# Four attention layers, three feed-forward layers and a routed top-two expert layer

A Trainium2 kernel in raw Bass, and a series of changes to it. Each change is traced through the code, then its result is given.

The kernel keeps the activations of eight items in `x_sb` and sends them through nine layers, numbered A0 to F3. `PLAN` overlaps the layers, all but MOE, by fixed offsets, and `walk` issues each engine's `stages` lists step by step in four slots, taking the layers of a step in turns. TensorE writes projections, scores, transposes and sums into eight PSUM banks; ScalarE and VectorE move them to SBUF, mostly to halves chosen by `it.k` or `g % 2`, GpSimd does the inverse roots, most masks and the indirect transfers, and the sync queue does the loads and stores. Order across engines comes mostly from `Event` counts: `wait` awaits a producer's count for an item, and TensorE's `claim` awaits the evacuation of the bank's previous occupant, found by `before_in_bank` and the `emptied` table.

## The inputs

The reference program's inputs, by name, type and shape:

~~~text
x: float32 [8, 128, 128]
ctx_1024: float32 [8, 128, 128]
_lenS2: int32 [8]
mask_BxSxS2_bf0: bool [8, 128, 128]
mask_BxSxS2_ik0: int32 [8, 128, 128]
g_xattn: float32 [4]
g_ffn: float32 [4]
L0_xattn_Wq: float32 [16, 64, 128]
L0_xattn_Wk: float32 [16, 64, 128]
L0_xattn_Wv: float32 [16, 64, 128]
L0_xattn_Wo: float32 [128, 1024]
L0_ffn_w_gate: float32 [512, 128]
L0_ffn_w_up: float32 [512, 128]
L0_ffn_w_down: float32 [128, 512]
L1_xattn_w_q: float32 [128, 128]
L1_xattn_w_k: float32 [128, 128]
L1_xattn_w_v: float32 [128, 128]
L1_xattn_w_o: float32 [128, 128]
L1_xattn_b_o: float32 [128]
L1_ffn_Wg: float32 [128, 8]
L1_ffn_W1: float32 [8, 128, 512]
L1_ffn_b1: float32 [8, 512]
L1_ffn_W2: float32 [8, 512, 128]
L1_ffn_b2: float32 [8, 128]
L2_xattn_W: float32 [128, 128]
L2_xattn_b: float32 [128]
L2_ffn_W_fc: float32 [512, 128]
L2_ffn_ln_w: float32 [512]
L2_ffn_ln_b: float32 [512]
L2_ffn_W_proj: float32 [128, 512]
L3_xattn_w_q: float32 [128, 128]
L3_xattn_b_q: float32 [128]
L3_xattn_w_k: float32 [128, 128]
L3_xattn_b_k: float32 [128]
L3_xattn_w_v: float32 [128, 128]
L3_xattn_b_v: float32 [128]
L3_xattn_w_o: float32 [128, 128]
L3_xattn_b_o: float32 [128]
L3_ffn_norm1_w: float32 [128]
L3_ffn_w1: float32 [512, 128]
L3_ffn_act_scale: float32 [1]
L3_ffn_act_bias: float32 [1]
L3_ffn_norm2_w: float32 [512]
L3_ffn_w2: float32 [128, 512]
~~~

## The kernel

This version passes the check below. Parts that the changes do not touch are left out, as marked.

~~~python
from contextlib import ExitStack
import concourse.bass as bass
from concourse import mybir
F32 = mybir.dt.float32
BF16 = mybir.dt.bfloat16
I32 = mybir.dt.int32
U8 = mybir.dt.uint8
U32 = mybir.dt.uint32
ALU = mybir.AluOpType
ACT = mybir.ActivationFunctionType
AX = mybir.AxisListType
P = 128
B = 8
N = B * P
H = 16
DK0 = 64
DK = P // H
GH = 4
G = H // GH
QW = 32
VW0 = DK0 + 1
F = 512
FT = F // P
NE = 8
TOPK = 2
CAP = -(-N * TOPK * 105 // (NE * 100))
SC = 3
SP_ = -(-CAP // SC)
SLOT = SC * SP_
REGION = N
NEG = -1e30
MAGIC = 1.5 * 2 ** 23
LN_EPS = 1e-5
RMS_EPS = 1e-8
VROW = GH * (P + DK)
STATS = 6
SLOTS = 4
PACK_FIRST = dict(ctxT=N, wkT_1=P, wkT_3=P, wvT_13=2 * P, ident=P, ones=P, causal=P, hmask=GH, bk_3=GH, bq_3=1, gates=8,
                  sumsel=P, x=N)
PACK_ATT0 = dict(wkT_0=H * DK0, wqT_0=H * DK0, wvT_0=H * DK0, woT_0=H * DK0)
PACK_REST = dict(kiota=P, utri=P, eiota=NE, piota=1, act_sb=2, lnw_2=FT, wg=NE, lnb_2=FT,
                 wqT_1=P, woT_1=P, wqT_3=P, woT_3=P, woT_2=P, bo_1=P, bo_2=P, bo_3=P, bv_3=1)
PACK_FFN = dict(gateT=F, upT=F, downT=F, fcT=F, projT=F, w1T=F, w2T=F, nw1=P, nw2=F)
PACK_CTX = dict(ctx=N, b2bc=NE * P)
PACKS = [PACK_FIRST, PACK_ATT0, PACK_REST, PACK_FFN, PACK_CTX]
EXPERT = F + FT + F
TERNARY = ["gateT", "upT", "downT", "fcT", "projT", "w1T", "w2T"]
class Item:
    def __init__(self, b, rep):
        self.b, self.rep, self.k = b, rep, rep % 2
    def back(self, n):
        return Item(self.b - n, self.rep - n) if self.rep - n >= 0 else None
class Event:
    def __init__(self, sem, per, base):
        self.sem, self.per, self.base = sem, per, base
    def at(self, item, j=None):
        return self.per * item.b + (self.base + (self.per if j is None else j))
def steps_of(offsets):
    last = max(at + B + LAG[n] for n, at in offsets.items())
    return [("steps", [(n, t - at) for n, at in offsets.items() if 0 <= t - at < B + LAG[n]]) for t in range(last)]
# ... lines 61 to 68 left out
def walk(eng, plan, stages, before={}, after={}, run=lambda layer, fn, it, *args: fn(it, *args)):
    def stage(layer, s, loop, lag, fn, *args):
        rep = s - lag
        if 0 <= rep < B:
            held = run(layer, fn, Item(rep if loop is None else 2 * loop + rep, rep), *args)
            if held is None:
                yield
            else:
                yield from held
    def slot(layer, s, entries, loop=None):
        for entry in entries:
            if entry is None:
                yield
                continue
            for_turns = entry if isinstance(entry, list) else [entry]
            yield from turns(*[stage(layer, s, loop, *e) for e in for_turns])
    def single(layer, s, loop=None):
        for n in range(SLOTS):
            for _ in slot(layer, s, stages[layer][n], loop):
                pass
    for what in plan:
        if what[0] == "steps":
            for at in what[1]:
                before.get(at, lambda: None)()
            for n in range(SLOTS):
                for _ in turns(*[slot(layer, s, stages[layer][n]) for layer, s in what[1] if layer in stages]):
                    pass
            for at in what[1]:
                after.get(at, lambda: None)()
        elif what[1] in stages:
            _, layer, first, passes = what
            if eng is None:
                for s in range(first, first + 2 * passes):
                    single(layer, s)
            else:
                with eng.Fori(0, passes) as i:
                    for s in range(first, first + 2):
                        single(layer, s, i)
RED_DONE = len(TERNARY) + 9
EXPERT_BUFS = 5
A0, F0, A1, ROUTE, MOE, A2, F2, A3, F3 = range(9)
LAG = [2, 2, 3, 1, 2, 3, 2, 3, 2]
KIND = ["att", "ffn", "att", "route", "moe", "att", "ffn", "att", "ffn"]
SIDE = [0, 1, 0, 1, None, 0, 1, 0, 1]
PLAN = (steps_of({F0: 4, A0: 0, A1: 8, ROUTE: 12})
        + [("steps", [(MOE, s)]) for s in range(NE + 2)]
        + steps_of({A2: 0, F2: 4, A3: 8, F3: 12}))
def build(nc, packs, mask0_d, mask1_d, lens_d, experts_d, xrows_d, yrows_d, out_d):
    with ExitStack() as ctx:
        def sb(name, shape, dt=F32):
            return ctx.enter_context(nc.sbuf_tensor(name, shape, dt))
        def sem(name):
            return ctx.enter_context(nc.semaphore(name))
        shared = {}
        def events(layer, **per):
            out = {}
            for name, n in per.items():
                key = f"{KIND[layer]}_{name}"
                s, base = shared.get(key) or (sem(key), 0)
                out[name] = Event(s, n, base)
                shared[key] = s, base + n * B
            return out
# ... lines 131 to 214 left out
        bank = [ctx.enter_context(nc.psum_tensor(f"bank{i}", [P, 512], F32)) for i in range(8)]
        S_BANK, T_BANK, O_BANK, R_BANK = (0, 1), (2, 3), (4, 5), (6, 7)
# ... lines 217 to 234 left out
        wsum_dve = sem("wsum_dve")
        wsum_pe = sem("wsum_pe")
        fold_dve = sem("fold_dve")
        fold_pe = sem("fold_pe")
        crow_clear = sem("crow_clear")
        act_b_ready = sem("act_b_ready")
        route_dve = sem("route_dve")
        route_act = sem("route_act")
        att = dict(ln=2, rs=3, xt=1, xt_sb=1, scores=G, max=G, probs=H, probsT=G, probsT_sb=G, pv=G, y=1, resid=1)
        ffn = dict(ln=2, xt=1, xt_sb=1, ht=1, ht_sb=1, y=1, resid=1)
        E = {
            A0: events(A0, **att, kps=2, k_sb=2, qps=2, q_sb=2, vps=2, v_sb=2, norm=2 * G, ot=2, ot_sb=2),
            F0: events(F0, **ffn, rs=2, gate=1, up=1, tanh=1, quant=8, hid=8),
            A1: events(A1, **att, q=1, q_sb=G, v=1, v_sb=1, norm=2),
            ROUTE: events(ROUTE, ln=2, rs=3, xt=1, xt_sb=1, logits=1, lg=4, before=1, places=1, row=2),
            MOE: events(MOE, xt=1, xt_sb=1, h=FT, gelu=FT, y=1, y_sb=2),
            A2: events(A2, sum=2, ln=2, rs=3, xt=1, xt_sb=1, scores=1, max=1, probs=1, probsT=1, probsT_sb=1, pv=1,
                       norm=2, ot=1, ot_sb=1, y=1, resid=1),
            F2: events(F2, **ffn, rs=3, up=1, gelu=1, hid=3, rs_hid=2),
            A3: events(A3, **att, q=1, q_sb=G, v=1, v_sb=1, norm=2),
            F3: events(F3, **ffn, rs=2, quant=7, up=1, relu=1, square=1, sumsq=1, rh=2, hq=7),
        }
        emptied = {
            (A0, "xt"): ("xt_sb", 1), (A0, "k0"): ("k_sb", 1), (A0, "k1"): ("k_sb", 2), (A0, "q0"): ("q_sb", 1),
            (A0, "q1"): ("q_sb", 2), (A0, "v0"): ("v_sb", 1), (A0, "v1"): ("v_sb", 2), (A0, "ot0"): ("ot_sb", 1),
            (A0, "ot1"): ("ot_sb", 2), (A0, "y"): ("resid", 1),
            (A2, "xt"): ("xt_sb", 1), (A2, "s"): ("probs", 1), (A2, "t"): ("probsT_sb", 1), (A2, "pv"): ("norm", 2),
            (A2, "ot"): ("ot_sb", 1), (A2, "y"): ("resid", 1),
            (F0, "xt"): ("xt_sb", 1), (F0, "gate"): ("hid", 1), (F0, "up"): ("hid", 2), (F0, "ht"): ("ht_sb", 1),
            (F0, "y"): ("resid", 1),
            (F3, "xt"): ("xt_sb", 1), (F3, "up"): ("relu", 1), (F3, "ht"): ("ht_sb", 1), (F3, "y"): ("resid", 1),
            (F2, "xt"): ("xt_sb", 1), (F2, "up"): ("gelu", 1), (F2, "ht"): ("ht_sb", 1), (F2, "y"): ("resid", 1),
            (ROUTE, "xt"): ("xt_sb", 1), (ROUTE, "lg"): ("lg", 2), (ROUTE, "places"): ("row", 1),
# ... lines 268 to 281 left out
        def wait(eng, layer, name, item, j=None):
            if item is not None:
                ev = E[layer][name]
                eng.wait_ge(ev.sem, ev.at(item, j))
# ... lines 286 to 289 left out
        PREVIOUS = {A1: A0, A2: A1, F2: ROUTE, A3: A2}
        BEFORE = {F0: A0, A1: F0, ROUTE: A1, A2: ROUTE, F2: A2, A3: F2, F3: A3}
        block = ctx.enter_context(nc.Block())
        @block.sync
        def _(sp):
            cut = sum(PACK_FIRST.values()) - N
            sp.dma_start(packed[0][:, 0:cut], packs[0][:, 0:cut]).then_inc(loaded[0], 16)
            sp.dma_start(packed[0][:, cut:], packs[0][:, cut:]).then_inc(loaded[5], 16)
            sp.dma_start(mask0_u8[:, :, :], mask0_d).then_inc(mask0_loaded, 16)
            sp.dma_start(packed[1][:, :], packs[1]).then_inc(loaded[1], 16)
            sp.dma_start(packed[2][:, :], packs[2]).then_inc(loaded[2], 16)
            sp.dma_start(packed[3][:, :], packs[3]).then_inc(loaded[3], 16)
            sp.dma_start(mask1_i32[:, :, :], mask1_d).then_inc(mask1_loaded, 16)
            sp.dma_start(lens_i[:, :], lens_d).then_inc(lens_loaded, 16)
            sp.dma_start(packed[4][:, :], packs[4]).then_inc(loaded[4], 16)
            def load_expert(e):
                sp.dma_start(expert[e % EXPERT_BUFS], experts_d[e]).then_inc(expert_loaded[e], 16)
            sp.wait_ge(rows_clear, 1)
            xrows = xrows_d.rearrange("(e r) d -> e r d", e=NE)
            yrows = yrows_d.rearrange("(e r) d -> e r d", e=NE)
            sp.dma_start(xrows[:, 0:SLOT, :].rearrange("e (p c) d -> p e (c d)", c=SC), x_in[0:SP_, :, :]).then_inc(rows_zeroed, 16)
            for e in range(0, NE, 4):
                dropped = yrows[e:e + 4, CAP:REGION, :].rearrange("e r d -> e (r d)").rearrange("e (p n) -> p e n", p=P)
                sp.dma_start(dropped, moe_rows[:, 0:4 * (REGION - CAP)].rearrange("p (e n) -> p e n", e=4)).then_inc(rows_zeroed, 16)
            for e in range(2):
                load_expert(e)
            wait(sp, A0, "y", Item(B - 1, B - 1))
            for e in range(2, EXPERT_BUFS):
                load_expert(e)
            sp.wait_ge(rows_zeroed, 48)
            sp.wait_ge(scattered, 16 * TOPK * B)
            for e in range(NE):
                sp.dma_start(x_in[0:SP_, e, :], xrows[e, 0:SLOT, :].rearrange("(p c) d -> p (c d)", c=SC)
                             ).then_inc(x_loaded[e], 16)
            for e in range(NE):
                wait(sp, MOE, "y_sb", Item(e, e))
                sp.dma_start(yrows[e, 0:SLOT, :].rearrange("(p c) d -> p (c d)", c=SC), y_out[0:SP_, e % 2, :]
                             ).then_inc(y_stored[e % 2], 16)
                if e + EXPERT_BUFS < NE:
                    wait(sp, MOE, "y", Item(e, e))
                    load_expert(e + EXPERT_BUFS)
            wait(sp, F3, "resid", Item(B - 1, B - 1))
            sp.dma_start(out_d, col["x"]).then_inc(stored, 16)
            sp.wait_ge(stored, 16)
        @block.gpsimd
        def _(pool):
            pool.memset(minus_half, -0.5).then_inc(pool_const, 1)
            for k in range(2):
                pool.memset(va0[:, k, :, DK0:VW0], 1.0).then_inc(cleared, 1)
            pool.memset(qz[:, :, :, :], 0.0).then_inc(cleared, 1)
            pool.memset(vz[:, :, :], 0.0).then_inc(cleared, 1)
            pool.memset(moe_rows[:, :], 0.0).then_inc(rows_clear, 1)
            pool.wait_ge(loaded[0], 16)
            pool.tensor_copy(identb[:, :], ident).then_inc(pool_const, 1)
            pool.tensor_copy(onesb[:, :], ones).then_inc(pool_const, 1)
            def masks():
                pool.wait_ge(loaded[2], 16)
                pool.tensor_copy(utrib[:, :], col["utri"]).then_inc(pool_const, 1)
                pool.wait_ge(mask1_loaded, 16)
                pool.tensor_scalar(neg1[:, :, :], mask1_i32[:, :, :], 0.0, NEG, ALU.is_equal, ALU.mult).then_inc(pool_const, 1)
                pool.wait_ge(lens_loaded, 16)
                pool.tensor_copy(lens_f[:, :], lens_i[:, :]).then_inc(pool_const, 1)
                pool.wait_ge(pool_const, 6)
                pool.tensor_scalar(qneg[:, :], lens_f[:, :], col["piota"], NEG, ALU.is_le, ALU.mult).then_inc(pool_const, 1)
                pool.wait_ge(pool_const, 7)
                for b in range(B):
                    pool.tensor_scalar(neg2[:, b, :], col["kiota"], lens_f[:, b:b + 1], qneg[:, b:b + 1], ALU.is_ge,
                                       ALU.mult).then_inc(pool_const, 1)
            def inverse_root(out, var, scale, eps, ev, it, at):
                pool.tensor_scalar(out, var, scale, eps, ALU.mult, ALU.add).then_inc(ev.sem, 1)
                pool.wait_ge(ev.sem, ev.at(it, at))
                pool.tensor_tensor(out, out, minus_half, ALU.pow).then_inc(ev.sem, 1)
            def rs(it, layer):
                z, k = SIDE[layer], it.k
                ev = E[layer]["rs"]
                wait(pool, layer, "ln", it)
                if it.rep == 0 and layer == A0:
                    pool.wait_ge(pool_const, 1)
                scale, eps = (1.0 + RMS_EPS, RMS_EPS * LN_EPS) if layer == F3 else (1.0, LN_EPS)
                inverse_root(rstd[z][:, k, 0:1], mv[z][:, k, 1:2], scale, eps, ev, it, 1)
                if layer in (F0, F3):
                    return
                if it.rep >= 2:
                    wait(pool, layer, "xt", it.back(2))
                elif layer in PREVIOUS:
                    wait(pool, PREVIOUS[layer], "xt", Item(B - 2 + k, B - 2 + k))
                pool.wait_ge(ev.sem, ev.at(it, 2))
                out = xn_all[:, it.b, :] if layer == ROUTE else xn[z][:, k, :]
                pool.tensor_scalar(out, x_sb[:, it.b, :], mv[z][:, k, 0:1], rstd[z][:, k, 0:1], ALU.subtract, ALU.mult).then_inc(ev.sem, 1)
            def rs_hid(it):
                wait(pool, F2, "hid", it, 2)
                inverse_root(rstd[1][:, it.k, 1:2], mv_h[:, it.k, 1:2], 1.0, LN_EPS, E[F2]["rs_hid"], it, 1)
            def rms_hid(it):
                wait(pool, F3, "sumsq", it)
                inverse_root(hs[:, it.k, 4:5], hs[:, it.k, 0:1], 1.0, RMS_EPS, E[F3]["rh"], it, 1)
            def scatter(it):
                wait(pool, ROUTE, "row", it)
                if it.rep == 0:
                    pool.wait_ge(rows_zeroed, 48)
# ... lines 389 to 391 left out
            def fetch(b):
                for j in range(TOPK):
                    pool.indirect_dma_start(y_got[:, b, j, :], None, yrows_d,
                                            bass.IndirectOffsetOnAxis(ap=row_of[:, b, j:j + 1], axis=0)
                                            ).then_inc(y_fetched[b], 16)
            def first_fetches():
                for k in range(2):
                    pool.wait_ge(y_stored[k], 16 * (NE // 2))
                fetch(0)
                fetch(1)
            def fetch_ahead(it):
                if it.rep + 2 < B:
                    fetch(it.rep + 2)
# ... lines 405 to 416 left out
        def _(act):
            def evac(dst, src, layer, name, **kw):
                act.activation(dst, src, ACT.Identity if kw else ACT.Copy, **kw).then_inc(E[layer][name].sem, 1)
            def xt_sb(it, layer):
                wait(act, layer, "xt", it)
                kw = dict(scale=float(P) ** -0.5) if layer == A2 else {}
                evac(xnT[SIDE[layer]][:, it.k, :], bank[R_BANK[0]][:, 0:P], layer, "xt_sb", **kw)
            def exps(it, layer, g):
                wait(act, layer, "max", it, g + 1)
                if g >= 2 or it.rep >= 1:
                    wait(act, layer, "probsT", it, g - 1)
                elif layer == A1:
                    wait(act, A0, "probsT", Item(B - 1, B - 1), g + 3)
                elif layer == A3:
                    wait(act, A2, "probsT", Item(B - 2 + g, B - 2 + g))
                for j in range(GH):
                    act.activation(prob[:, g % 2, P * j:P * j + P], bank[S_BANK[g % 2]][:, P * j:P * j + P], ACT.Exp,
                                   bias=mx[:, g % 2, j:j + 1]).then_inc(E[layer]["probs"].sem, 1)
            def probsT_sb(it, layer, g):
                wait(act, layer, "probsT", it, g + 1)
                evac(probT[:, g % 2, :], bank[T_BANK[g % 2]][:, :], layer, "probsT_sb")
            def k_sb(it, c):
                wait(act, A0, "kps", it, c + 1)
                evac(k0[:, it.k, 512 * c:512 * c + 512], bank[R_BANK[0]][:, :], A0, "k_sb")
            def q_sb0(it, c):
                wait(act, A0, "qps", it, c + 1)
                evac(qT[:, it.k, 512 * c:512 * c + 512], bank[R_BANK[1]][:, :], A0, "q_sb", scale=float(DK0) ** -0.5)
            def q_sb(it, layer):
                wait(act, layer, "q", it)
                for g in range(G):
                    rows = slice(32 * g, 32 * g + 32)
                    kw = dict(bias=col["bq_3"][rows]) if layer == A3 else {}
                    evac(qz[rows, it.k, g, :], bank[R_BANK[1]][rows, 0:P], layer, "q_sb", **kw)
            def v_sb(it, layer):
                wait(act, layer, "v", it)
                wait(act, layer, "pv", it.back(2))
                into = vz[:, it.k, :].rearrange("p (g n) -> p g n", g=G)[:, :, 0:P].rearrange("p g (j n) -> p g j n", j=GH)[:, :, :, 0:DK]
                evac(into, bank[R_BANK[0]][:, 0:P].rearrange("p (g j d) -> p g j d", g=G, j=GH), layer, "v_sb")
            def ot_sb(it, layer):
                wait(act, layer, "ot", it)
                evac(oT[:, it.k, 0:P], bank[R_BANK[0]][:, 0:P], layer, "ot_sb")
            def exps2(it):
                wait(act, A2, "scores", it)
                wait(act, A2, "max", it)
                act.activation(prob[:, it.k, 0:P], bank[S_BANK[it.k]][:, 0:P], ACT.Exp, bias=mx[:, it.k, 0:1],
                               accum_out=rden[:, it.k, 1:2]).then_inc(E[A2]["probs"].sem, 1)
            def probsT_sb2(it):
                wait(act, A2, "probsT", it)
                evac(probT[:, it.k, 0:P], bank[O_BANK[1 - it.k]][:, 0:P], A2, "probsT_sb")
            def xq_sb(it, layer):
                wait(act, layer, "xt", it)
                evac(xqT[:, it.k, :], bank[R_BANK[0]][:, 0:P], layer, "xt_sb", bias=minus_magic)
            def hq_sb(it, layer):
                wait(act, layer, "ht", it)
                evac(hqT[:, it.k, :], bank[bank_of_ht[layer]][:, :], layer, "ht_sb", bias=minus_magic)
            def tanh_gate(it):
                wait(act, F0, "gate", it)
                wait(act, F0, "quant", it, 7)
                wait(act, F0, "hid", it.back(2), 1)
                act.activation(sg[:, it.k, :], bank[T_BANK[0]][:, :], ACT.Tanh, scale=qs[:, it.k, 3:4]
                               ).then_inc(E[F0]["tanh"].sem, 1)
            def relu3(it):
                k = it.k
                wait(act, F3, "up", it)
                wait(act, F3, "quant", it)
                act.activation(sg[:, k, :], bank[bank_of_up[F3]][:, :], ACT.Relu, scale=qs[:, k, 3:4]
                               ).then_inc(E[F3]["relu"].sem, 1)
            def sumsq3(it):
                k = it.k
                wait(act, F3, "square", it)
                wait(act, F3, "rh", it.back(2))
                act.activation(sg[:, k, :], hid[:, k, :], ACT.Square, bias=act_b, scale=float(F) ** -0.5, accum_out=hs[:, k, 0:1]
                               ).then_inc(E[F3]["sumsq"].sem, 1)
            def gelu2(it):
                wait(act, F2, "up", it)
                act.activation(hid[:, it.k, :], bank[bank_of_up[F2]][:, :], ACT.Gelu).then_inc(E[F2]["gelu"].sem, 1)
            def hT_sb2(it):
                wait(act, F2, "ht", it)
                evac(hid2[:, it.k, :], bank[bank_of_ht[F2]][:, :], F2, "ht_sb")
            def gelu_e(it):
                wait(act, MOE, "y", it.back(2))
                for t in range(FT):
                    wait(act, MOE, "h", it, t + 1)
                    act.activation(hT[:, it.k, t, :], bank[t][:, 0:SLOT], ACT.Gelu_apprx_tanh,
                                   bias=expert[it.b % EXPERT_BUFS][:, F + t:F + t + 1]).then_inc(E[MOE]["gelu"].sem, 1)
            def k4_sb(n, c):
                act.wait_ge(k4_pe, 2 * n + c + 1)
                for j in range(GH):
                    kw = dict(bias=bk_s[:, j:j + 1]) if n else {}
                    act.activation(kz4[:, 4 * c:4 * c + 4, j, :], bank[K4_BANK[n][c]][:, :].rearrange("p (b t) -> p b t", b=4),
                                   ACT.Identity, scale=col["hmask"][:, j:j + 1], **kw).then_inc(k4_act, 1)
            def prepare():
                act.wait_ge(loaded[0], 16)
                act.activation(tanh_g[:, :], col["gates"], ACT.Tanh).then_inc(gates_ready, 1)
                k4_sb(0, 0)
            def route_exp():
                act.wait_ge(route_dve, 1)
                act.activation(w_tok[:, :, :], w_tok[:, :, :], ACT.Exp).then_inc(route_act, 1)
            def attention(layer):
                return [
                    [(2, exps, layer, 3), (2, probsT_sb, layer, 2)],
                    [(1, exps, layer, 0), (2, probsT_sb, layer, 3)],
                    [(1, exps, layer, 1), (1, probsT_sb, layer, 0), (0, xt_sb, layer)],
                    [(1, exps, layer, 2), (1, probsT_sb, layer, 1), (0, q_sb, layer), (0, v_sb, layer)]]
            stages = {
                A0: [[(1, exps, A0, 0), (2, probsT_sb, A0, 3), (0, k_sb, 0)],
                     [(1, exps, A0, 1), (1, probsT_sb, A0, 0), (0, k_sb, 1), (0, xt_sb, A0)],
                     [(1, exps, A0, 2), (1, probsT_sb, A0, 1), (0, q_sb0, 0)],
                     [(1, exps, A0, 3), (1, probsT_sb, A0, 2), (0, q_sb0, 1)]],
                F0: [[], [], [None, None, (0, xq_sb, F0), (1, hq_sb, F0)], [None, None, (0, tanh_gate)]],
                A1: attention(A1),
                ROUTE: [[], [], [(0, xt_sb, ROUTE)], []],
                MOE: [[(1, gelu_e)], [], [], []],
                A2: [[(1, xt_sb, A2), (2, exps2)], [], [(3, ot_sb, A2), (2, probsT_sb2)], []],
                F2: [[], [(1, gelu2), (2, hT_sb2)], [], [(0, xt_sb, F2)]],
                A3: attention(A3),
                F3: [[(1, relu3)], [(1, sumsq3), None, (2, hq_sb, F3)], [], [None, None, (0, xq_sb, F3)]],
            }
            act.wait_ge(prep_dve, 1)
            act.wait_ge(cleared, 4)
            prepare()
            walk(act, PLAN, stages, before={(MOE, 0): route_exp}, after={(ROUTE, B): lambda: k4_sb(1, 0)})
        @block.tensor
        def _(pe):
            def before_in_bank(layer, piece, b):
                mine = bank_of(layer, piece, b)
                here = order.index((layer, piece, b))
                return next((p for p in reversed(order[:here]) if bank_of(*p) == mine), None)
            def claim(it, layer, piece):
# ... lines 546 to 578 left out
            def xt(it, layer):
                if layer in (F0, F3):
                    wait(pe, layer, "quant", it, 6)
                else:
                    wait(pe, layer, "rs", it)
                claim(it, layer, "xt")
                src = xn_all[:, it.b, :] if layer == ROUTE else (xm if layer in (F0, F3) else xn[SIDE[layer]])[:, it.k, :]
                pe.transpose(bank[R_BANK[0]][:, 0:P], src, ident).then_inc(E[layer]["xt"].sem, 1)
            def mask_scores(it, layer, g):
                claim(it, layer, f"s{g}")
                if it.rep == 0 and g == 0:
                    if layer == A0:
                        pe.wait_ge(prep_dve, 2)
                    pe.wait_ge(pool_const, 3 if layer == A0 else 5)
                pe.matmul(bank[S_BANK[g % 2]][:, :].rearrange("p (h t) -> p h t", h=GH), identb[:, :],
                          (neg0 if layer == A0 else neg1)[:, bass.ds(it.b, 1), :].to_broadcast([P, GH, P]), start=True, stop=False)
            def scores0(it, c):
                for a in range(2):
                    mask_scores(it, A0, 2 * c + a)
                wait(pe, A0, "q_sb", it, 1 + c)
                wait(pe, A0, "k_sb", it, 1 + c)
                for i in range(GH):
                    t = slice(P * (GH * c + i), P * (GH * c + i) + P)
                    for a in range(2):
# ... lines 603 to 605 left out
                        if i == GH - 1:
                            mm_.then_inc(E[A0]["scores"].sem, 1)
            def scores(it, layer, g):
                if layer == A1:
                    mask_scores(it, layer, g)
                else:
                    claim(it, layer, f"s{g}")
                wait(pe, layer, "q_sb", it, g + 1)
                if it.rep == 0 and g == 0:
                    pe.wait_ge(k4_act, 4 if layer == A1 else 8)
# ... lines 616 to 678 left out
            def q(it, layer):
                wait(pe, layer, "xt_sb", it)
                claim(it, layer, "q")
                pe.matmul(bank[R_BANK[1]][:, 0:P], col["wqT_1" if layer == A1 else "wqT_3"], xnT[0][:, it.k, :],
                          start=True, stop=True).then_inc(E[layer]["q"].sem, 1)
# ... lines 684 to 688 left out
            def ot2(it):
                wait(pe, A2, "norm", it)
                claim(it, A2, "ot")
                pe.transpose(bank[R_BANK[0]][:, 0:P], o_n[:, it.k, 0:P], ident).then_inc(E[A2]["ot"].sem, 1)
# ... lines 693 to 711 left out
            def probsT2(it):
                wait(pe, A2, "probs", it)
                claim(it, A2, "t")
                pe.transpose(bank[O_BANK[1 - it.k]][:, 0:P], prob[:, it.k, 0:P], ident).then_inc(E[A2]["probsT"].sem, 1)
# ... lines 716 to 735 left out
            def y_ffn(it, layer, w):
# ... lines 737 to 745 left out
                mm_.then_inc(E[layer]["y"].sem, 1)
            def logits(it):
                wait(pe, ROUTE, "xt_sb", it)
                claim(it, ROUTE, "lg")
                pe.matmul(bank[T_BANK[1]][:, 0:NE], xnT[1][:, it.k, :], col["wg"], start=True, stop=True
                          ).then_inc(E[ROUTE]["logits"].sem, 1)
            def xt_e(it):
                pe.wait_ge(x_loaded[it.b], 16)
                claim(it, MOE, "xt")
                for c in range(SC):
                    mm_ = pe.transpose(bank[R_BANK[0]][:, SP_ * c:SP_ * c + SP_], x_in[0:SP_, it.b, P * c:P * c + P],
                                       ident[0:SP_, 0:SP_])
                mm_.then_inc(E[MOE]["xt"].sem, 1)
            def hidden(it, piece):
                t = int(piece[1])
                claim(it, MOE, piece)
                if t == 0:
                    pe.wait_ge(expert_loaded[it.b], 16)
                    wait(pe, MOE, "xt_sb", it)
                pe.matmul(bank[t][:, 0:SLOT], expert[it.b % EXPERT_BUFS][:, P * t:P * t + P], xeT[:, it.k, :],
                          start=True, stop=True).then_inc(E[MOE]["h"].sem, 1)
            def down(it):
                claim(it, MOE, "y")
                wait(pe, MOE, "gelu", it)
                w = expert[it.b % EXPERT_BUFS]
                for c in range(SC):
                    for t in range(FT):
                        mm_ = pe.matmul(bank[O_BANK[it.k]][0:SP_, P * c:P * c + P], hT[:, it.k, t, SP_ * c:SP_ * c + SP_],
                                        w[:, F + FT + P * t:F + FT + P * t + P], start=(t == 0), stop=(t == FT - 1))
                mm_.then_inc(E[MOE]["y"].sem, 1)
            def k4(n, c):
                pe.matmul(bank[K4_BANK[n][c]][:, :], col["wkT_3" if n else "wkT_1"],
                          ctxT[:, 4 * c:4 * c + 4, :].rearrange("p b t -> p (b t)"), start=True, stop=True).then_inc(k4_pe, 1)
            def keys3():
                wait(pe, A1, "resid", Item(B - 1, B - 1))
                k4(1, 0)
                wait(pe, A1, "norm", Item(B - 1, B - 1))
                k4(1, 1)
            def prepare():
                pe.wait_ge(loaded[0], 16)
                for c in range(2):
                    k4(0, c)
                pe.wait_ge(loaded[1], 16)
            def banks_free():
                pe.wait_ge(k4_act, 4)
                pe.wait_ge(k4_dve, 4)
            def weight_sums():
                pe.wait_ge(wsum_dve, len(TERNARY))
                wait(pe, A0, "v_sb", Item(2, 2))
                pe.matmul(bank[R_BANK[0]][:, 0:len(TERNARY)], ones, asum[:, :], start=True, stop=True).then_inc(wsum_pe, 1)
                pe.wait_ge(wsum_dve, len(TERNARY) + 1)
            def places(it):
                claim(it, ROUTE, "places")
                wait(pe, ROUTE, "lg", it)
                wait(pe, ROUTE, "before", it)
                out = bank[R_BANK[0]][:, 0:NE]
                pe.matmul(out, utrib[:, :], chosen[:, it.b, :], start=True, stop=False)
                pe.matmul(out, onesb[:, :], before_b[:, it.b, :], start=False, stop=True).then_inc(E[ROUTE]["places"].sem, 1)
            def fold():
                pe.wait_ge(tern_dve, 3 * len(TERNARY))
                wait(pe, ROUTE, "row", Item(B - 1, B - 1))
                for t in range(FT):
                    pe.matmul(bank[R_BANK[1]][0:1, 0:P], col["lnb_2"][:, t:t + 1], tern["projT"][:, P * t:P * t + P],
                                    start=(t == 0), stop=(t == FT - 1))
                pe.matmul(bank[R_BANK[1]][0:1, P:2 * P], col["bv_3"], col["woT_3"], start=True, stop=True).then_inc(fold_pe, 1)
            def attention(layer):
                return [
                    [(1, scores, layer, 0), (2, probsT, layer, 2), (2, pv, layer, 1)],
                    [(1, scores, layer, 1), (2, probsT, layer, 3), (2, pv, layer, 2), (3, y, layer)],
                    [(1, scores, layer, 2), (1, probsT, layer, 0), (2, pv, layer, 3), (0, xt, layer)],
                    [(1, scores, layer, 3), (1, probsT, layer, 1), (0, q, layer), (0, v, layer), (1, pv, layer, 0)]]
            stages = {
                A0: [[(1, scores0, 0), (2, probsT, A0, 3), (2, pv0, 2), (0, proj0, "k", 0)],
                     [(0, proj0, "k", 1), (1, probsT, A0, 0), (2, pv0, 3), (0, xt, A0), (2, ot0, 0), (0, proj0, "v", 0)],
                     [(1, scores0, 1), (1, probsT, A0, 1), (1, pv0, 0), (0, proj0, "q", 0), (2, ot0, 1)],
                     [(0, proj0, "v", 1), (1, probsT, A0, 2), (1, pv0, 1), (0, proj0, "q", 1), (2, y0)]],
                F0: [[(2, y_ffn, F0, tern["downT"]), (1, up, F0, "up", tern["upT"][:, :], xqT)], [],
                     [None, None, (0, xt, F0), (1, ht, F0)],
                     [None, None, None, (0, up, F0, "gate", tern["gateT"][:, :], xqT)]],
                A1: attention(A1),
                ROUTE: [[(1, logits)], [None, None, None, None, (1, places)], [(0, xt, ROUTE)], []],
                MOE: [[(0, xt_e), (1, hidden, "h0"), (1, hidden, "h1"), (1, hidden, "h2"), (1, hidden, "h3"), (2, down)],
                      [], [], []],
                A2: [[(1, xt, A2)], [(3, ot2), (2, probsT2)], [(1, scores2)], [(2, pv2), (3, y, A2)]],
                F2: [[(1, up, F2, "up", tern["fcT"][:, :], xnT[1])], [(2, ht, F2)], [None, None, (2, y_ffn, F2, projw)], [(0, xt, F2)]],
                A3: attention(A3),
                F3: [[(1, up, F3, "up", tern["w1T"][:, :], xqT)], [None, None, (2, ht, F3)], [None, None, (2, y_ffn, F3, tern["w2T"])],
                     [None, None, (0, xt, F3)]],
            }
            def pieces(layer, fn, args):
                if fn is xt:
# ... lines 837 to 854 left out
            def note(layer, fn, it, *args):
                order.extend((layer, piece, it.rep) for piece in pieces(layer, fn, (it, *args)[1:]))
            walk(None, PLAN, stages, run=note)
            def ternary_ready(n):
                return lambda: pe.wait_ge(tern_dve, 3 * n)
# ... lines 860 to 865 left out
        def _(dve):
# ... lines 867 to 876 left out
            def xs(it):
                return x_sb[:, bass.ds(it.b, 1), :]
            def ln_stats(it, layer):
                if layer == A0:
                    if it.rep == 0:
                        dve.wait_ge(loaded[5], 16)
                elif layer == A2:
                    wait(dve, A2, "sum", it)
                else:
                    wait(dve, BEFORE[layer], "resid", it)
                do = chain(layer, "ln", it)
                z = SIDE[layer]
                yield from do(dve.bn_stats(stats[z][:, it.k, :], xs(it)))
                yield from do(dve.bn_aggr(mv[z][:, it.k, :], stats[z][:, it.k, :]), hold=False)
            def resid(it, layer):
                n = {A0: 0, A1: 1, A2: 2, A3: 3, F2: 6}[layer]
                wait(dve, layer, "y", it)
                out = bank[bank_of_y.get(layer, R_BANK[1])][:, 0:P].rearrange("p (a n) -> p a n", a=1)
                dve.scalar_tensor_tensor(xs(it), out, tanh_g[:, n:n + 1], xs(it), ALU.mult, ALU.add
                                         ).then_inc(E[layer]["resid"].sem, 1)
            def resid_q(it, layer):
                wait(dve, layer, "y", it)
                scale = hs[:, it.k, 7:8]
                out = bank[bank_of_y[layer]][:, 0:P].rearrange("p (a n) -> p a n", a=1)
                dve.scalar_tensor_tensor(xs(it), out, scale, xs(it), ALU.mult, ALU.add).then_inc(E[layer]["resid"].sem, 1)
            def top_of(it, layer, g):
                wait(dve, layer, "scores", it, g + 1)
                dve.tensor_reduce(mx[:, g % 2, :], bank[S_BANK[g % 2]][:, :].rearrange("p (h t) -> p h t", h=GH), AX.X, ALU.max,
                                  negate=True).then_inc(E[layer]["max"].sem, 1)
            def v_sb(it, c):
                wait(dve, A0, "vps", it, c + 1)
                wait(dve, A0, "pv", it.back(2), 2 * c + 2)
                dve.tensor_copy(va0[:, it.k, 8 * c:8 * c + 8, 0:DK0], bank[R_BANK[0]][:, :].rearrange(
                    "p (h n) -> p h n", h=8)).then_inc(E[A0]["v_sb"].sem, 1)
# ... lines 911 to 931 left out
            def top2(it):
                wait(dve, A2, "scores", it)
                dve.tensor_reduce(mx[:, it.k, 0:1], bank[S_BANK[it.k]][:, 0:P], AX.X, ALU.max, negate=True).then_inc(E[A2]["max"].sem, 1)
# ... lines 935 to 1066 left out
            def xeT_sb(it):
                wait(dve, MOE, "xt", it)
                wait(dve, MOE, "h", it.back(2))
                dve.tensor_copy(xeT[:, it.k, :], bank[R_BANK[0]][:, 0:SLOT]).then_inc(E[MOE]["xt_sb"].sem, 1)
# ... lines 1071 to 1089 left out
            def sum_stats(it):
                yield from moe_sum(it)
                yield from ln_stats(it, A2)
            class Count:
                def __init__(self, s):
                    self.s, self.n = s, 0
                def do(self, ins, hold=True):
                    ins.then_inc(self.s, 1)
                    self.n += 1
                    if hold:
                        dve.wait_ge(self.s, self.n)
            rt = Count(route_dve)
            sums, ternary = Count(wsum_dve), Count(tern_dve)
            def weights(it):
                for n in {1: range(0, 4), 2: range(4, 7)}.get(it.rep, ()):
                    dve.wait_ge(loaded[3], 16)
# ... lines 1106 to 1140 left out
            def prepare():
                dve.memset(minus_magic, -MAGIC).then_inc(prep_dve, 1)
                dve.memset(crow[:, :], 0.0).then_inc(crow_clear, 1)
                dve.wait_ge(loaded[0], 16)
                dve.wait_ge(mask0_loaded, 16)
                dve.scalar_tensor_tensor(neg0[:, :, :], mask0_u8[:, :, :], NEG,
                                         col["causal"].rearrange("p (a t) -> p a t", a=1).to_broadcast([P, B, P]),
                                         ALU.mult, ALU.min).then_inc(prep_dve, 1)
                dve.tensor_scalar(bk_s[:, :], col["bk_3"], float(DK) ** -0.5, None, ALU.mult).then_inc(prep_dve, 1)
                k4_sb(0, 1)
                dve.wait_ge(cleared, 4)
                dve.wait_ge(gates_ready, 1)
# ... lines 1153 to 1157 left out
                    dve.tensor_scalar(kz4[:, 4 * c:4 * c + 4, j, :], bank[K4_BANK[n][c]][:, :].rearrange("p (b t) -> p b t", b=4),
                                      col["hmask"][:, j:j + 1], bk_s[:, j:j + 1] if n else None, ALU.mult, *([ALU.add] if n else [])
                                      ).then_inc(k4_dve, 1)
            def squared_bias():
                dve.tensor_scalar(act_b, col["act_sb"][:, 1:2], float(F) ** -0.5, None, ALU.mult).then_inc(act_b_ready, 1)
            def attention(layer):
                return [
                    [(1, top_of, layer, 0), (0, ln_stats, layer)],
                    [(1, top_of, layer, 1), (3, resid, layer)],
                    [(1, top_of, layer, 2)],
                    [(1, top_of, layer, 3), (2, norm, layer)]]
            stages = {
                A0: [[(1, top_of, A0, 0), (1, top_of, A0, 1), (0, ln_stats, A0), (2, norm0, 2)],
                     [(2, norm0, 3), (2, ot_sb0, 0), (0, v_sb, 0), (0, weights)],
                     [(1, top_of, A0, 2), (1, top_of, A0, 3), (1, norm0, 0), (2, ot_sb0, 1)],
                     [(0, v_sb, 1), (1, norm0, 1), (2, resid, A0)]],
                F0: [[(2, resid_q, F0), (1, hid0), (0, ln_stats, F0)], [(0, quant0)], [], [None, None, None, (0, gate0)]],
                A1: attention(A1),
                ROUTE: [[(0, ln_stats, ROUTE), (1, choose)], [(1, row_numbers)], [], []],
                MOE: [[(0, xeT_sb), (2, y_sb)], [], [], []],
                A2: [[[(3, norm2), (0, sum_stats)]], [], [], [(1, top2), (3, resid, A2)]],
                F2: [[(0, ln_stats, F2)], [], [[(1, hid2_stats), (2, resid, F2)]], [(1, hid2_ln)]],
                A3: attention(A3),
                F3: [[(0, ln_stats, F3), (1, square3)], [(0, quant3)], [(0, scale3), (2, resid_q, F3)], [(1, hq3)]],
            }
            prepare()
            walk(dve, PLAN, stages, before={(A0, 3): means, (MOE, 0): weigh_experts, (A2, 0): fold, (F3, 0): squared_bias},
                 after={(ROUTE, B): lambda: k4_sb(1, 1)})
def pack(arrays, pack_):
    import numpy as np
    return np.ascontiguousarray(np.concatenate([arrays[n].reshape(P, w) for n, w in pack_.items()], axis=1))
def kernel(**inputs):
    import numpy as np
    import concourse.bacc as bacc
    from concourse.bass_utils import run_bass_kernel_spmd as run
    a = {k: np.asarray(v) for k, v in inputs.items()}
# ... lines 1194 to 1196 left out
    def heads_T(w):
        return w.transpose(2, 0, 1).reshape(P, H * DK0)
    def tiles(w):
        return w.reshape(-1, P, w.shape[1]).transpose(1, 0, 2).reshape(P, -1)
    def top_row(v):
        out = np.zeros((P, P), f)
        out[0] = v
        return out
    def everywhere(v):
        return np.broadcast_to(v.reshape(1, -1), (P, v.size))
# ... lines 1207 to 1238 left out
    args = [nc.dram_tensor(k, v.shape, mybir.dt.from_np(v.dtype), kind="ExternalInput").ap() for k, v in arrays.items()]
    out = nc.dram_tensor("out_d", (P, N), F32, kind="ExternalOutput").ap()
    n = len(PACKS)
    xrows = nc.dram_tensor("xrows_d", (NE * REGION, P), F32, kind="Internal").ap()
    yrows = nc.dram_tensor("yrows_d", (NE * REGION, P), F32, kind="Internal").ap()
# ... lines 1244 to 1247 left out
~~~

## The check

Each version is built for the chip and then run in the instruction-level simulator with its race detector on. The run must end, and the outputs must be finite and agree with the reference within bounds. A version can fail by a data race (a PSUM bank conflict among them), a semaphore race, a deadlock, NaN or inf, wrong values, a read of memory that it has not written, or a refusal by the build. The simulator fills memory that was never written with NaN and refuses most reads of bytes that still belong to an earlier tile.

## Change 1, to the kernel above

~~~diff
--- before.py
+++ after.py
@@ -515,7 +515,7 @@
             def attention(layer):
                 return [
                     [(2, exps, layer, 3), (2, probsT_sb, layer, 2)],
-                    [(1, exps, layer, 0), (2, probsT_sb, layer, 3)],
+                    [(1, exps, layer, 0), None, (2, probsT_sb, layer, 3)],
                     [(1, exps, layer, 1), (1, probsT_sb, layer, 0), (0, xt_sb, layer)],
                     [(1, exps, layer, 2), (1, probsT_sb, layer, 1), (0, q_sb, layer), (0, v_sb, layer)]]
             stages = {
~~~

The change puts an empty turn before `probsT_sb` of group 3 in slot 1 of the ScalarE `attention` list. Two things are to be checked: whether the order in which ScalarE issues `probsT_sb` against the other layers' slot 1 entries, such as `hT_sb2` and `hq_sb`, leaves no circular wait, and whether each half of `probT` is rewritten only after the earlier `pv` has read it.

In `walk` a `None` takes a turn, and an entry whose `rep` lies outside 0 to `B` - 1 takes none. On ScalarE slot 1 is empty for F0, ROUTE and A2, and A0's last slot 1 entries run at step 8, before A1's first `probsT_sb` of group 3 at step 10. A3 shares slot 1 with F2 and F3. `hT_sb2` has the first or second turn and stays ahead. At steps 14 to 16 `probsT_sb` joins `hq_sb` in the third turn, where A3 precedes F3. Only step 17, where `exps` has run out, alters: `sumsq3` of item 4 precedes `probsT_sb` of item 7. It awaits `square`, from VectorE slot 0, and `rh` of item 2. TensorE work that needs `probsT_sb` of item 7, group 3, comes behind its `probsT` in slot 1, and so behind the `up` of F3's item 4 in slot 0, so no circle arises.

`probsT_sb` waits for `probsT` of its group. TensorE issues `pv` 0 and 1 before `probsT` 2 and 3 respectively, and `pv` 2 and 3 before the next item's `probsT` 0 and 1 respectively. The Trainium skill's TensorE page states that matmuls, transposes included, complete in program order, so each half has been read.

Verdict: it passes the check.

Result: the version passed the check.

## Change 2, to the kernel above

~~~diff
--- before.py
+++ after.py
@@ -449,7 +449,6 @@
                     evac(qz[rows, it.k, g, :], bank[R_BANK[1]][rows, 0:P], layer, "q_sb", **kw)
             def v_sb(it, layer):
                 wait(act, layer, "v", it)
-                wait(act, layer, "pv", it.back(2))
                 into = vz[:, it.k, :].rearrange("p (g n) -> p g n", g=G)[:, :, 0:P].rearrange("p g (j n) -> p g j n", j=GH)[:, :, :, 0:DK]
                 evac(into, bank[R_BANK[0]][:, 0:P].rearrange("p (g j d) -> p g j d", g=G, j=GH), layer, "v_sb")
             def ot_sb(it, layer):
@@ -515,9 +514,9 @@
             def attention(layer):
                 return [
                     [(2, exps, layer, 3), (2, probsT_sb, layer, 2)],
-                    [(1, exps, layer, 0), (2, probsT_sb, layer, 3)],
+                    [(1, exps, layer, 0), (2, probsT_sb, layer, 3), (0, v_sb, layer)],
                     [(1, exps, layer, 1), (1, probsT_sb, layer, 0), (0, xt_sb, layer)],
-                    [(1, exps, layer, 2), (1, probsT_sb, layer, 1), (0, q_sb, layer), (0, v_sb, layer)]]
+                    [(1, exps, layer, 2), (1, probsT_sb, layer, 1), (0, q_sb, layer)]]
             stages = {
                 A0: [[(1, exps, A0, 0), (2, probsT_sb, A0, 3), (0, k_sb, 0)],
                      [(1, exps, A0, 1), (1, probsT_sb, A0, 0), (0, k_sb, 1), (0, xt_sb, A0)],
@@ -810,10 +809,10 @@
                 pe.matmul(bank[R_BANK[1]][0:1, P:2 * P], col["bv_3"], col["woT_3"], start=True, stop=True).then_inc(fold_pe, 1)
             def attention(layer):
                 return [
-                    [(1, scores, layer, 0), (2, probsT, layer, 2), (2, pv, layer, 1)],
+                    [(1, scores, layer, 0), (2, probsT, layer, 2), (2, pv, layer, 1), (0, v, layer)],
                     [(1, scores, layer, 1), (2, probsT, layer, 3), (2, pv, layer, 2), (3, y, layer)],
                     [(1, scores, layer, 2), (1, probsT, layer, 0), (2, pv, layer, 3), (0, xt, layer)],
-                    [(1, scores, layer, 3), (1, probsT, layer, 1), (0, q, layer), (0, v, layer), (1, pv, layer, 0)]]
+                    [(1, scores, layer, 3), (1, probsT, layer, 1), (0, q, layer), (1, pv, layer, 0)]]
             stages = {
                 A0: [[(1, scores0, 0), (2, probsT, A0, 3), (2, pv0, 2), (0, proj0, "k", 0)],
                      [(0, proj0, "k", 1), (1, probsT, A0, 0), (2, pv0, 3), (0, xt, A0), (2, ot0, 0), (0, proj0, "v", 0)],
~~~

The change issues `v` in slot 0 on TensorE and `v_sb` in slot 1 on ScalarE, and removes the wait of `v_sb` on `pv` two items back. Two things are to be checked: whether every claim of `R_BANK[0]` around the moved `v` can be met, and whether all `pv` reads of a `vz` half are ordered before `v_sb` rewrites that half.

At A1's s = 2, TensorE issues `v` of item 2 in slot 0, then in slot 2 the `xt` of F0 and the `xt` of A1, all into `R_BANK[0]`. ScalarE issues `v_sb` in slot 1, then `xq_sb` and `xt_sb` in slot 2. Here the evacuations come in the order of the claims, so these claims of `R_BANK[0]` can be met.

`v_sb` of item 2 rewrites all four groups of `vz` half 0, which `pv` of item 0 reads. `pv` 0 of item 0 went out at s = 1. At s = 2 slot 0 holds `probsT` 2, `pv` 1, then `v` of item 2; slot 1 holds `scores` 1, `probsT` 3, `pv` 2; slot 2 holds `pv` 3. So `wait(act, layer, "v", it)` covers `pv` 0 and 1 only. Just ahead of `v_sb`, ScalarE issues `probsT_sb` of item 0, group 3, whose wait extends the cover to `probsT` 3.

The next TensorE work is `pv` of group 2, and no ScalarE wait reaches it or `pv` of group 3. ScalarE can write item 2's values into `vz` half 0 while `pv` of item 0 still reads it, a data race.

Verdict: it fails with a data race.

Result: the version failed with a data race.

~~~text
RaceCondition: Single-core race (core 0)
WRITE(vz) without proper synchronization with prior op READ(vz) which is PE instruction #809, but this WRITE is only synchronized with PE instructions through #808.
Prior Instruction I-3308 :  PE Matmult wait:S[att_probsT_sb]>=35 out=[dt.float32@bank4_set:[[512, 32], [1, 128]]] in=[dt.float32@probT_set:[[1024, 128], [1, 128]], dt.float32@vz_set+256:[[1088, 128], [1, 32]]] start_tensor_calc=False stop_tensor_calc=False tile_size=(128, 32) tile_position=(0, 0) 
Current Instruction I-1148 : ACT Activation wait:S[att_v]>=3 out=[dt.float32@vz_set:[[1088, 128], [136, 4], [32, 4], [1, 8]]] in=[dt.float32@bank6_set:[[512, 128], [1, 128]], 0, 1, 0] func=ActivationFunctionType.Copy  update:S[att_v_sb]++1
~~~

## Change 3, to the kernel above

~~~diff
--- before.py
+++ after.py
@@ -449,7 +449,6 @@
                     evac(qz[rows, it.k, g, :], bank[R_BANK[1]][rows, 0:P], layer, "q_sb", **kw)
             def v_sb(it, layer):
                 wait(act, layer, "v", it)
-                wait(act, layer, "pv", it.back(2))
                 into = vz[:, it.k, :].rearrange("p (g n) -> p g n", g=G)[:, :, 0:P].rearrange("p g (j n) -> p g j n", j=GH)[:, :, :, 0:DK]
                 evac(into, bank[R_BANK[0]][:, 0:P].rearrange("p (g j d) -> p g j d", g=G, j=GH), layer, "v_sb")
             def ot_sb(it, layer):
~~~

The change removes from the ScalarE `v_sb` its wait on the `pv` event of the item two back. Two things are to be checked: whether the remaining wait on `v` places all `pv` reads of that `vz` half before the rewrite, and whether later ScalarE writes, such as `probsT_sb` into `probT`, are ordered behind `pv` without the removed wait.

TensorE's `attention` list puts `pv` 0 of item s - 2 in slot 3 of step s - 1, and `pv` 1, 2 and 3 of that item in slots 0, 1 and 2 of step s. `v` of item s stands in slot 3 of step s. Items s and s - 2 share `it.k`, hence one half of `vz`. The Trainium skill's TensorE page states that matmuls start and complete in program order, so once `wait(act, layer, "v", it)` passes, all four `pv` have read the half. For items 0 and 1 `it.back(2)` is `None`, so no wait is lost there; A3's first two items follow A1's `pv` of items 6 and 7, which TensorE issued in the earlier part of `PLAN`.

`probsT_sb` writes half `g % 2` of `probT` after its own wait on `probsT`. TensorE issues `pv` 0 and 1 ahead of `probsT` 2 and 3 respectively, and `pv` 2 and 3 ahead of the next item's `probsT` 0 and 1 respectively. `exps` awaits `probsT` itself, and `q_sb` awaits `q`, which follows the `scores` of two items back. None of these leans on the removed line, and dropping a wait adds no circle.

Verdict: it passes the check.

Result: the version passed the check.

## Change 4, on top of change 1

~~~diff
--- before.py
+++ after.py
@@ -449,7 +449,6 @@
                     evac(qz[rows, it.k, g, :], bank[R_BANK[1]][rows, 0:P], layer, "q_sb", **kw)
             def v_sb(it, layer):
                 wait(act, layer, "v", it)
-                wait(act, layer, "pv", it.back(2))
                 into = vz[:, it.k, :].rearrange("p (g n) -> p g n", g=G)[:, :, 0:P].rearrange("p g (j n) -> p g j n", j=GH)[:, :, :, 0:DK]
                 evac(into, bank[R_BANK[0]][:, 0:P].rearrange("p (g j d) -> p g j d", g=G, j=GH), layer, "v_sb")
             def ot_sb(it, layer):
@@ -519,18 +518,43 @@
                     [(1, exps, layer, 1), (1, probsT_sb, layer, 0), (0, xt_sb, layer)],
                     [(1, exps, layer, 2), (1, probsT_sb, layer, 1), (0, q_sb, layer), (0, v_sb, layer)]]
             stages = {
-                A0: [[(1, exps, A0, 0), (2, probsT_sb, A0, 3), (0, k_sb, 0)],
-                     [(1, exps, A0, 1), (1, probsT_sb, A0, 0), (0, k_sb, 1), (0, xt_sb, A0)],
-                     [(1, exps, A0, 2), (1, probsT_sb, A0, 1), (0, q_sb0, 0)],
-                     [(1, exps, A0, 3), (1, probsT_sb, A0, 2), (0, q_sb0, 1)]],
-                F0: [[], [], [None, None, (0, xq_sb, F0), (1, hq_sb, F0)], [None, None, (0, tanh_gate)]],
+                A0: [
+                    [(1, exps, A0, 0), (0, k_sb, 0), None, (2, probsT_sb, A0, 3)],
+                    [(1, exps, A0, 1), (0, k_sb, 1), (0, xt_sb, A0), (1, probsT_sb, A0, 0)],
+                    [(1, exps, A0, 2), None, (1, probsT_sb, A0, 1), (0, q_sb0, 0)],
+                    [(1, exps, A0, 3), (1, probsT_sb, A0, 2), (0, q_sb0, 1)]],
+                F0: [
+                    [],
+                    [],
+                    [None, (0, xq_sb, F0), None, None, None, (1, hq_sb, F0)],
+                    [None, None, (0, tanh_gate)]],
                 A1: attention(A1),
-                ROUTE: [[], [], [(0, xt_sb, ROUTE)], []],
-                MOE: [[(1, gelu_e)], [], [], []],
-                A2: [[(1, xt_sb, A2), (2, exps2)], [], [(3, ot_sb, A2), (2, probsT_sb2)], []],
-                F2: [[], [(1, gelu2), (2, hT_sb2)], [], [(0, xt_sb, F2)]],
+                ROUTE: [
+                    [],
+                    [],
+                    [None, (0, xt_sb, ROUTE)],
+                    []],
+                MOE: [
+                    [(1, gelu_e)],
+                    [],
+                    [],
+                    []],
+                A2: [
+                    [None, None, (1, xt_sb, A2), (2, exps2)],
+                    [],
+                    [(3, ot_sb, A2), (2, probsT_sb2)],
+                    []],
+                F2: [
+                    [],
+                    [(1, gelu2), (2, hT_sb2)],
+                    [],
+                    [(0, xt_sb, F2)]],
                 A3: attention(A3),
-                F3: [[(1, relu3)], [(1, sumsq3), None, (2, hq_sb, F3)], [], [None, None, (0, xq_sb, F3)]],
+                F3: [
+                    [(1, relu3)],
+                    [(1, sumsq3), None, (2, hq_sb, F3)],
+                    [],
+                    [None, (0, xq_sb, F3)]],
             }
             act.wait_ge(prep_dve, 1)
             act.wait_ge(cleared, 4)
@@ -810,10 +834,10 @@
                 pe.matmul(bank[R_BANK[1]][0:1, P:2 * P], col["bv_3"], col["woT_3"], start=True, stop=True).then_inc(fold_pe, 1)
             def attention(layer):
                 return [
-                    [(1, scores, layer, 0), (2, probsT, layer, 2), (2, pv, layer, 1)],
+                    [(1, scores, layer, 0), (2, probsT, layer, 2), (2, pv, layer, 1), (0, v, layer)],
                     [(1, scores, layer, 1), (2, probsT, layer, 3), (2, pv, layer, 2), (3, y, layer)],
                     [(1, scores, layer, 2), (1, probsT, layer, 0), (2, pv, layer, 3), (0, xt, layer)],
-                    [(1, scores, layer, 3), (1, probsT, layer, 1), (0, q, layer), (0, v, layer), (1, pv, layer, 0)]]
+                    [(1, scores, layer, 3), (1, probsT, layer, 1), (0, q, layer), (1, pv, layer, 0)]]
             stages = {
                 A0: [[(1, scores0, 0), (2, probsT, A0, 3), (2, pv0, 2), (0, proj0, "k", 0)],
                      [(0, proj0, "k", 1), (1, probsT, A0, 0), (2, pv0, 3), (0, xt, A0), (2, ot0, 0), (0, proj0, "v", 0)],
@@ -821,7 +845,7 @@
                      [(0, proj0, "v", 1), (1, probsT, A0, 2), (1, pv0, 1), (0, proj0, "q", 1), (2, y0)]],
                 F0: [[(2, y_ffn, F0, tern["downT"]), (1, up, F0, "up", tern["upT"][:, :], xqT)], [],
                      [None, None, (0, xt, F0), (1, ht, F0)],
-                     [None, None, None, (0, up, F0, "gate", tern["gateT"][:, :], xqT)]],
+                     [None, (0, up, F0, "gate", tern["gateT"][:, :], xqT)]],
                 A1: attention(A1),
                 ROUTE: [[(1, logits)], [None, None, None, None, (1, places)], [(0, xt, ROUTE)], []],
                 MOE: [[(0, xt_e), (1, hidden, "h0"), (1, hidden, "h1"), (1, hidden, "h2"), (1, hidden, "h3"), (2, down)],
@@ -1171,7 +1195,7 @@
                      [(2, norm0, 3), (2, ot_sb0, 0), (0, v_sb, 0), (0, weights)],
                      [(1, top_of, A0, 2), (1, top_of, A0, 3), (1, norm0, 0), (2, ot_sb0, 1)],
                      [(0, v_sb, 1), (1, norm0, 1), (2, resid, A0)]],
-                F0: [[(2, resid_q, F0), (1, hid0), (0, ln_stats, F0)], [(0, quant0)], [], [None, None, None, (0, gate0)]],
+                F0: [[(2, resid_q, F0), (1, hid0), (0, ln_stats, F0)], [(0, quant0)], [], [None, None, (0, gate0)]],
                 A1: attention(A1),
                 ROUTE: [[(0, ln_stats, ROUTE), (1, choose)], [(1, row_numbers)], [], []],
                 MOE: [[(0, xeT_sb), (2, y_sb)], [], [], []],
~~~

The change respaces ScalarE turns, moves `v`, F0's `gate` matmul and `gate0` earlier, and drops the `pv` wait in `v_sb`. Two things are to be checked: whether claims of `T_BANK[0]` by `gate` and A0's `probsT` agree with ScalarE's order of `probsT_sb` and `tanh_gate`, and whether claims of `R_BANK[0]` by `v` and `xt` agree with its order of `xt_sb` and `v_sb`.

F0's item 0 meets A0 at s = 4, where lag 1 gives item 3; within a turn F0 precedes A0. In slot 3 TensorE now issues `gate`, then `probsT` of item 3, group 2, both in `T_BANK[0]`. `emptied` gives `(F0, "gate"): ("hid", 1)`, so that transpose awaits `hid` at 1. `tanh_gate` awaits this same count from two items back before rewriting `sg`, so the count means that `sg` has been read, which needs the item's own `tanh_gate`. ScalarE has `probsT_sb` of item 3, group 2, in the second turn and `tanh_gate` in the third.

So `probsT` waits for `hid`, `hid` for `tanh_gate`, `tanh_gate` stands behind `probsT_sb`, and `probsT_sb` waits for `probsT` at 4 × 3 + 3 = 15. VectorE's `gate0` also stands behind `norm0` of group 1, whose `pv0` lies behind the blocked transpose.

In A1 `v` (slot 0) and `xt` (slot 2) share `R_BANK[0]`, while ScalarE issues `xt_sb` in slot 2 and `v_sb` in slot 3. `xt` needs `v_sb`, which stands behind `xt_sb`, which needs `xt`: a second circle. A1 starts at step 8, so the one at step 4 is met first.

Verdict: it deadlocks.

Result: the version deadlocked.

~~~text
DeadlockException: Deadlock detected!
simulate(): machine quiescent with 21 timeline(s) still parked — deadlock:
  core 0 I-173: parked on SemWait { wait: SyncWait { sync_type: semaphore, id: 176, ant_name: Some("ffn_ln"), wait_mode: sem_ge_imm, wait_value: Some(4), wait_reg: None }, receive_overhead_ns: 35 }
  core 0 I-175: parked on DeviceAcquire { device: Engine { engine: Pool, component: WAIT_STAGE }, role: OTHER, parts: DeviceParts { mask: 65535, mode: 0 } }
  core 0 I-177: parked on DeviceAcquire { device: Engine { engine: Pool, component: WAIT_STAGE }, role: OTHER, parts: DeviceParts { mask: 65535, mode: 0 } }
  core 0 I-179: parked on DeviceAcquire { device: Engine { engine: Pool, component: WAIT_STAGE }, role: OTHER, parts: DeviceParts { mask: 65535, mode: 0 } }
[cut]
~~~
